# A change to a kernel

A Trainium2 kernel in raw Bass. Each change is traced through the code before it is run; then its result is given, and at the end why.

## The inputs

From the reference program:

~~~python
kernel_name = 'mk_adj_ffn_d2_adj_r2_b71f40'
~~~

The reference program's inputs, by name, type and shape:

~~~text
x: float32 [32, 256, 128]
adj: float32 [32, 256, 256]
L0_gnn_w_se: float32 [3, 128]
L0_gnn_b_se: float32 [3]
L0_gnn_conv1_w: float32 [128, 128, 1]
L0_gnn_bn1_g: float32 [128]
L0_gnn_bn1_b: float32 [128]
L0_gnn_bn1_m: float32 [128]
L0_gnn_bn1_v: float32 [128]
L0_gnn_conv2_w: float32 [128, 128, 17]
L0_gnn_bn2_g: float32 [128]
L0_gnn_bn2_b: float32 [128]
L0_gnn_bn2_m: float32 [128]
L0_gnn_bn2_v: float32 [128]
L0_gnn_w_msg: float32 [128, 128]
L0_gnn_b_msg: float32 [128]
L0_gnn_w_ih: float32 [384, 256]
L0_gnn_b_ih: float32 [384]
L0_gnn_w_hh: float32 [384, 128]
L0_gnn_b_hh: float32 [384]
L0_ffn_W_in: float32 [128, 644]
L0_ffn_conv_w: float32 [384, 4]
L0_ffn_conv_b: float32 [384]
L0_ffn_dt_bias: float32 [4]
L0_ffn_A_log: float32 [4]
L0_ffn_D: float32 [4]
L0_ffn_norm_w: float32 [256]
L0_ffn_W_out: float32 [256, 128]
L0_ffn_W_lin: float32 [128, 128]
L0_ffn_b_lin: float32 [128]
L1_gnn_weight: float32 [128, 128]
L1_gnn_bias: float32 [128]
L1_ffn_router_w: float32 [8, 128]
L1_ffn_w1: float32 [8, 341, 128]
L1_ffn_w2: float32 [8, 128, 341]
L1_ffn_w3: float32 [8, 341, 128]
~~~

## The kernel

This version passes the check below. Parts that the changes do not touch are left out, as marked.

~~~python
from contextlib import ExitStack
import concourse.bass as bass
from concourse import mybir
F32 = mybir.dt.float32
F32R = mybir.dt.float32r
ACT = mybir.ActivationFunctionType
ALU = mybir.AluOpType
AX = mybir.AxisListType
P = 128
BS = 32
N = 256
T = 4
G = 2
S = T * P
STEPS = BS * N // S
NT = STEPS * T
# ... lines 17 to 23 left out
    def live(self):
        return not isinstance(self.t, int) or 0 <= self.t < self.steps
# ... lines 26 to 34 left out
def need(eng, sem, count):
    if isinstance(count, int) and count <= 0:
        return
    eng.wait_ge(sem, count)
# ... lines 39 to 51 left out
class Phase:
# ... lines 53 to 58 left out
    def sb(self, name, shape, dt=F32):
        return self.ctx.enter_context(self.nc.sbuf_tensor(self.name + name, shape, dt))
    def pair(self, name, shape):
        return Pair(self.sb(name + "_hi", shape, F32R), self.sb(name + "_lo", shape, F32R))
    def psum(self, name, shape):
        return self.ctx.enter_context(self.nc.psum_tensor(self.name + name, shape, F32))
# ... lines 65 to 87 left out
def gnn_phase(nc, x_dram, adjT_dram, adj_dram, w, X, norm, eye):
    TAPS = 17
# ... lines 90 to 92 left out
    MS = M + EVEN - 1
# ... lines 94 to 97 left out
    with ExitStack() as ctx:
# ... lines 99 to 115 left out
        minus_half = sb("minus_half", [P, 4])
# ... lines 117 to 119 left out
        stats = sb("stats", [P, 2, T, 6])
# ... lines 121 to 126 left out
        xs = pair("xs", [P, 2, S])
# ... lines 128 to 130 left out
        hs = pair("hs", [P, G, MS])
# ... lines 132 to 178 left out
        stats_done, mv_done, veps_done, rstd_done = sem("stats_done"), sem("mv_done"), sem("veps_done"), sem("rstd_done")
# ... lines 180 to 187 left out
        dist_done, exp_done, masked, A_split = (sem(s) for s in ("dist_done", "exp_done", "masked", "A_split"))
        conv2_done, v_ready, xc_hi_f, xc_split = (sem(s) for s in ("conv2_done", "v_ready", "xc_hi_f", "xc_split"))
        nmp_done, nmp_hi, nmp_split = sem("nmp_done"), sem("nmp_hi"), sem("nmp_split")
        ghn_done, gh_ready, r_done, z_done, n_done = (sem(s) for s in ("ghn_done", "gh_ready", "r_done", "z_done", "n_done"))
        tr_ready, tz_ready, rg_ready, u_ready, tn_ready, d_ready, g_ready, hT_ready = (
            sem(s) for s in ("tr_ready", "tz_ready", "rg_ready", "u_ready", "tn_ready", "d_ready", "g_ready", "hT_ready"))
        back_done, x_updated = sem("back_done"), sem("x_updated")
# ... lines 195 to 218 left out
        def _(pool):
# ... lines 220 to 242 left out
            def body(s):
# ... lines 244 to 247 left out
                if isinstance(s.t, int) and s.t == 0:
                    pool.wait_ge(w_in[CONV2], 16)
                    taps = stages[CONV2][:].rearrange("p (k d) -> p k d", k=TAPS)
# ... lines 251 to 272 left out
        def _(act):
# ... lines 274 to 282 left out
            def body(s):
# ... lines 284 to 343 left out
                if b.live():
                    act.wait_ge(r_done, b.t + 1)
                    need(act, rg_ready, b.t)
                    act.activation(tr[:], p_r[:], ACT.Tanh, bias=scales[:, 4:5], scale=0.5).then_inc(tr_ready, 1)
                    act.wait_ge(z_done, b.t + 1)
                    need(act, g_ready, b.t)
                    act.activation(tz[:], p_z[:], ACT.Tanh, bias=scales[:, 5:6], scale=0.5).then_inc(tz_ready, 1)
                    act.wait_ge(u_ready, b.t + 1)
                    need(act, hT_ready, b.t)
                    act.activation(tn[:], n_arg[:], ACT.Tanh, bias=vecs[:, B_IH + 2:B_IH + 3]).then_inc(tn_ready, 1)
                if s.live():
                    act.wait_ge(dist_done, s.t + 1)
                    need(act, masked, s.t)
                    act.activation(E[:], p_dist[:], ACT.Exp).then_inc(exp_done, 1)
                    act.wait_ge(rows_in[s.p], 16 * (s.u + 1))
                    for j in range(T):
                        need(act, deg_done, T * s.t + j - 1)
                        act.activation(summed[:, j % 2], adj[:, s.p, j], ACT.Copy, accum_out=norm[:, 0, bass.ds(s.t * T + j, 1)]).then_inc(deg_done, 1)
            run_steps(act, body, 1)
        @block.vector
        def _(dve):
            def body(s):
# ... lines 366 to 379 left out
                if b.live():
                    dve.wait_ge(exp_done, b.t + 1)
                    dve.wait_ge(adj_in[b.p], 16 * (b.u + 1))
                    dve.tensor_tensor(Am[:], E[:], adjT[:, b.p], ALU.mult).then_inc(masked, 1)
                    dve.wait_ge(masked, b.t + 1)
# ... lines 385 to 409 left out
                if a.live():
                    dve.wait_ge(x_hi_f, 2 * (a.t + 1))
                    need(dve, n_done, a.t - 1)
                    dve.tensor_tensor(xs.lo[:, a.p], p_xT[:], xs.hi[:, a.p].bitcast(F32), ALU.subtract).then_inc(x_split, 1)
# ... lines 414 to 421 left out
                if c.live():
                    dve.wait_ge(back_done, c.t + 1)
                    xt = X[:, bass.ts(c.t, T), :].rearrange("p t d -> p (t d)")
                    dve.tensor_tensor(xt, xt, p_back, ALU.add).then_inc(x_updated, 1)
# ... lines 426 to 455 left out
                if b.live():
# ... lines 457 to 459 left out
                    if c.live():
                        dve.wait_ge(x_updated, c.t + 1)
                        need(dve, next_norm, c.t)
                    dve.scalar_tensor_tensor(out=v[:], in0=tr[:], scalar=1.0, in1=gh[:], op0=ALU.add, op1=ALU.mult).then_inc(rg_ready, 1)
                if c.live():
                    if not b.live():
                        dve.wait_ge(x_updated, c.t + 1)
                        need(dve, next_norm, c.t)
                    for j in range(T):
                        dve.bn_stats(next_stats[:, j, :], X[:, c.t * T + j, :]).then_inc(next_stats_done, 1)
# ... lines 470 to 476 left out
                if c.live():
                    if not b.live():
                        dve.wait_ge(next_stats_done, T * (c.t + 1))
                    for j in range(T):
                        dve.bn_aggr(next_mv[:, j, :], next_stats[:, j, :]).then_inc(next_mv_done, 1)
                    dve.wait_ge(next_mv_done, T * (c.t + 1))
                    dve.tensor_copy(norm[:, 1:3, bass.ds(c.t * T, T)], next_mv[:].rearrange("p t k -> p k t")).then_inc(next_norm, 1)
            run_steps(dve, body, 3)
        @block.tensor
        def _(pe):
            pe.wait_ge(eye_in, 16)
            def body(s):
# ... lines 489 to 560 left out
                if b.live():
                    pe.wait_ge(xc_split, b.t + 1)
                    pe.wait_ge(nmp_split, b.t + 1)
                    for k, (bank, done) in enumerate(((p_r, r_done), (p_z, z_done), (p_n, n_done))):
# ... lines 565 to 571 left out
HEADS = 4
HD = 64
DI = HEADS * HD
DS = 64
XBC = DI + 2 * DS
TAPS = 4
DT, NEG_CUM = 0, 1
def mamba_weights(nc, ctx, w):
    shapes = {
        "w_in": ([P, DI + XBC], w["W_in_zx"]),
        "w_outT": ([P, DI], w["W_outT"]),
# ... lines 583 to 585 left out
        "never": ([P, P], w["never"]),
        "b_lin": ([P, P], spread(w["b_lin"])),
    }
    return {name: (ctx.enter_context(nc.sbuf_tensor("m_" + name, shape, F32)), src) for name, (shape, src) in shapes.items()}
def mamba_phase(nc, w, next_weights, X, XT, table, norm, inv, cum_dram, eye):
# ... lines 591 to 597 stand in the diff
        w_in, w_outT, w_lin, vecs, D, never, b_lin = (next_weights[name][0] for name in ("w_in", "w_outT", "w_lin", "vecs", "D", "never", "b_lin"))
        w_dt = sb("w_dt", [P, SEQ_ROWS + P])
        per_row = sb("per_row", [P, 2])
        A_pos = sb("A_pos", [P, 1])
        ones_row = sb("ones_row", [P, N])
        dt_, dA, cum_ = (sb(s, [P, N]) for s in ("dt", "dA", "cum_rows"))
        w_out = sb("w_out", [P, 2, P])
        minus_half, ones, eps = sb("minus_half", [P, T]), sb("ones", [P, 1]), sb("eps", [P, 1])
        cum = sb("cum", [P, 2, HEADS, S])
        late = sb("late", [P, 2, HEADS, G, P])
        c_ = sb("c", [P, 2, 3, G, N])
        xs = sb("xs", [P, 3, 2, S])
        zs = sb("zs", [P, 3, 2, S])
        Bt, Ct = sb("Bt", [DS, 2, S]), sb("Ct", [DS, 2, S])
        xdt = sb("xdt", [P, 2, T, DI])
        dec = sb("dec", [P, G, HEADS, NB])
        W = sb("W", [P, 2, G, HEADS, NB])
        skip = sb("skip", [P, 2, P])
        y2 = sb("y2", [P, 2, 2, S])
        sq = sb("sq", [P, 2, S])
        sqs = sb("sqs", [P, S])
        ms, rs = sb("ms", [P, 2, T]), sb("rs", [P, 2, T])
        stats = sb("stats", [P, T, 6])
        xn = y2[:].rearrange("p a k s -> p (a k s)")[:, 0:3 * S].rearrange("p (b t d) -> p b t d", b=3, t=T)
        logs, rough, vr, vrr = (sqs[:, k * P:(k + 1) * P].rearrange("p (k t) -> p k t", k=2) for k in range(4))
        absu, e_, l_, u_ = (sq[:, k // 2, k % 2 * N:(k % 2 + 1) * N] for k in range(4))
        p_x = ph.psum("p_x", [P, 3, S])
        p_zY = ph.psum("p_zY", [P, 2, S])
        p_hG = ph.psum("p_hG", [P, 2, S])
# ... lines 627 to 632 stand in the diff
        p_turned = [bank.rearrange("p (c d) -> p c d", c=2) for bank in (p_hG[:, 0, 0:N], p_o[:, N:2 * N])]
        names = ("cleared rows_in next_loaded eps_ready ones_ready logs_done rough_done chain inv_ready xn_ready xT_done XT_ready dt_done A_ready "
                 "abs_ready e_ready l_ready u_ready dt_ready dA_ready cum_ready turned_done table_ready written "
                 "consts w2_done w2_ready x_done first_tap taps z_done zs_ready xs_ready B_ready C_ready xh_done xdt_ready G_done "
                 "masked first_late late_biased late_ready dec_ready W_ready Y_done y2_ready sq_ready sqs_ready ss_done ms_ready rs_ready out_done biased x_updated skip_ready stats_done mv_done")
# ... lines 638 to 647 stand in the diff
        def _(sp):
            sp.dma_start(per_row[:], w["dt_rows"]).then_inc(q["rows_in"], 16)
            sp.wait_ge(q["cleared"], 1)
            sp.dma_start(w_dt[:, SEQ_ROWS:P], w["W_dt"]).then_inc(q["rows_in"], 16)
            for dst, src in next_weights.values():
                sp.dma_start(dst[:], src).then_inc(q["next_loaded"], 16)
            sp.wait_ge(q["cum_ready"], 1)
            sp.dma_start(cum_dram.rearrange("h (j l) -> j h l", l=N), cum_[:]).then_inc(q["written"], 16)
# ... lines 656 to 662 stand in the diff
            pool.memset(eps[:], EPS).then_inc(q["eps_ready"], 1)
            pool.memset(w_dt[:], 0.0).then_inc(q["cleared"], 1)
            pool.memset(ones_row[:], 1.0).then_inc(q["ones_ready"], 1)
            pool.memset(minus_half[:], -0.5).then_inc(q["consts"], 1)
            pool.memset(ones[:], 1.0).then_inc(q["consts"], 1)
            pool.wait_ge(q["consts"], 2)
# ... lines 669 to 680 stand in the diff
                    pool.tensor_tensor(rows[:, :, :, 0], rows[:, :, :, 0], triangle, ALU.add).then_inc(q["masked"], 1)
                    if s:
                        pool.wait_ge(q["table_ready"], 4)
                        pool.tensor_tensor(late[:, s % 2], rows[:, :, :, 1], late_bias(s), ALU.add).then_inc(q["late_biased"], 1)
                        pool.wait_ge(q["late_biased"], s)
                        pool.tensor_tensor(late[:, s % 2], late[:, s % 2], triangle, ALU.add).then_inc(q["late_ready"], 1)
                    for half in range(2):
# ... lines 688 to 696 stand in the diff
            act.wait_ge(q["eps_ready"], 1)
            act.activation(logs[:], norm[:, 0:3:2], ACT.Ln, bias=eps[:, 0:1]).then_inc(q["logs_done"], 1)
            act.wait_ge(q["logs_done"], 1)
            act.activation(rough[:], logs[:], ACT.Exp, scale=-0.5).then_inc(q["rough_done"], 1)
            act.wait_ge(q["rows_in"], 16 * 2)
            act.activation(A_pos[:], per_row[:, 1:2], ACT.Exp).then_inc(q["A_ready"], 1)
            def first_taps(s):
                for k in range(3):
                    act.wait_ge(q["x_done"], 3 * s + k + 1)
                    last_tap = k * TAPS + TAPS - 1
                    act.activation(c_[:, s % 2, k], p_x[:, k].rearrange("p (g n) -> p g n", g=G), ACT.Identity, scale=vecs[:, last_tap:last_tap + 1],
                                   bias=vecs[:, 3 * TAPS + k:3 * TAPS + k + 1]).then_inc(q["first_tap"], 1)
            for s in range(STEPS):
# ... lines 710 to 712 left out
            act.activation(absu[:], p_dt, ACT.Abs, bias=per_row[:, 0:1]).then_inc(q["abs_ready"], 1)
            act.wait_ge(q["abs_ready"], 1)
            act.activation(e_[:], absu[:], ACT.Exp, scale=-1.0).then_inc(q["e_ready"], 1)
            act.wait_ge(q["e_ready"], 1)
            act.activation(l_[:], e_[:], ACT.Ln, bias=1.0).then_inc(q["l_ready"], 1)
            act.wait_ge(q["next_loaded"], 16 * len(next_weights))
            first_taps(0)
            act.wait_ge(q["w2_done"], 1)
            for k in range(2):
                act.activation(w_out[:, k, :], p_w2[:, k], ACT.Copy, scale=vecs[:, 15 + k:16 + k]).then_inc(q["w2_ready"], 1)
            pieces = table[:].rearrange("p (j c) k h -> p k c j h", c=2)
            act.wait_ge(q["turned_done"], 1)
# ... lines 725 to 771 stand in the diff
            dve.wait_ge(q["rough_done"], 1)
            dve.scalar_tensor_tensor(out=vr[:], in0=norm[:, 0:3:2], scalar=EPS, in1=rough[:], op0=ALU.add, op1=ALU.mult).then_inc(q["chain"], 1)
            dve.wait_ge(q["chain"], 1)
            dve.scalar_tensor_tensor(out=vrr[:], in0=vr[:], scalar=-0.5, in1=rough[:], op0=ALU.mult, op1=ALU.mult).then_inc(q["chain"], 1)
# ... lines 776 to 778 left out
            for s in range(STEPS):
                need(dve, q["xT_done"], s - 2)
                for j in range(T):
                    t = s * T + j
                    dve.tensor_scalar(xn[:, s % 3, j, :], X[:, t, :], norm[:, 1, t:t + 1], inv[:, 1, t:t + 1], ALU.subtract, ALU.mult).then_inc(q["xn_ready"], 1)
            def later_taps(s):
                for tap in range(TAPS - 1):
                    shift = TAPS - 1 - tap
                    for k in range(3):
                        if tap == 0:
                            dve.wait_ge(q["first_tap"], 3 * s + k + 1)
                        else:
                            dve.wait_ge(q["taps"], 9 * s + 3 * (tap - 1) + k + 1)
                        out = c_[:, s % 2, k, :, shift:]
                        x = p_x[:, k].rearrange("p (g n) -> p g n", g=G)[:, :, 0:N - shift]
                        dve.scalar_tensor_tensor(out=out, in0=x, scalar=vecs[:, k * TAPS + tap:k * TAPS + tap + 1], in1=out, op0=ALU.mult, op1=ALU.add).then_inc(q["taps"], 1)
            dve.wait_ge(q["next_loaded"], 16 * len(next_weights))
            for k in range(2):
                dve.tensor_scalar(skip[:, k], eye[:], D[:, k:k + 1], None, ALU.mult).then_inc(q["skip_ready"], 1)
# ... lines 798 to 802 left out
            dve.wait_ge(q["dt_ready"], 1)
            dve.wait_ge(q["A_ready"], 1)
            dve.tensor_scalar(dA[:], dt_[:], A_pos[:, 0:1], -1.0, ALU.mult, ALU.mult).then_inc(q["dA_ready"], 1)
            dve.wait_ge(q["dA_ready"], 1)
# ... lines 807 to 856 stand in the diff
                xT = XT[:, s * S:(s + 1) * S]
                for k in range(3):
                    pe.matmul(p_x[:, k], w_in[:, DI + k * P:DI + (k + 1) * P], xT, start=True, stop=True).then_inc(q["x_done"], 1)
            for i in range(STEPS + 1):
                s, b = i, i - 1
                if live(s):
                    pe.wait_ge(q["xn_ready"], T * (s + 1))
                    need(pe, q["XT_ready"], s - 2)
                    for j in range(T):
                        last = pe.transpose(p_xT[s % 3][:, j * P:(j + 1) * P], xn[:, s % 3, j, :], eye[:])
                    last.then_inc(q["xT_done"], 1)
                if live(b):
# ... lines 869 to 871 left out
                    for g in range(G):
                        j = b * G + g
                        last = pe.matmul(p_dt, w_dt[:, SEQ_ROWS - HEADS * j:SEQ_ROWS - HEADS * j + P], XT[:, j * N:(j + 1) * N], start=j == 0, stop=j == BS - 1)
# ... lines 875 to 881 left out
            pe.wait_ge(q["XT_ready"], STEPS)
            for k in range(2):
                last = pe.matmul(p_zY[:, k], w_in[:, k * P:(k + 1) * P], XT[:, 0:S], start=True, stop=True)
            last.then_inc(q["z_done"], 1)
            def turn(src, k):
                for c in range(2):
                    last = pe.transpose(p_turned[k][:, c], src[:, c * P:(c + 1) * P], eye[:])
                last.then_inc(q["turned_done"], 1)
# ... lines 890 to 898 stand in the diff
                    x_product(s)
                    if s == 1:
                        pe.wait_ge(q["cum_ready"], 1)
                        turn(cum_, NEG_CUM)
                    need(pe, q["zs_ready"], s)
                    need(pe, q["y2_ready"], s - 2)
                    for k in range(2):
                        last = pe.matmul(p_zY[:, k], w_in[:, k * P:(k + 1) * P], xT, start=True, stop=True)
# ... lines 907 to 959 stand in the diff
TOPK = 2
H = 341
HP = H + 1
CH = [(0, P), (P, P), (2 * P, H - 2 * P)]
PASS = NT + EX
RUN = PASS - 1
# ... lines 966 to 978 left out
def dispatch_phase(nc, w, X, norm, dinv, rows, source, words, filled, pad_at, nothing, experts, adjT_dram, sorted_dram, eye):
# ... lines 980 to 984 left out
    TG = GROUP * T
    PICK, DEST = TAKE, TAKE + 1
    KE = TOPK * EX
    END = STEPS + DEST + 1
    w1, w3, w2 = experts
    with ExitStack() as ctx:
        ph = Phase(nc, ctx, "c_")
        sb, sem = ph.sb, ph.sem
        weight, bias = sb("weight", [P, P]), sb("bias", [P, P])
        router, rev = sb("router", [P, EX]), sb("rev", [P, EX])
        before, ones = sb("before", [P, P]), sb("ones", [P, P])
# ... lines 996 to 1006 left out
        scale, shift = sb("scale", [P, 2, T]), sb("shift", [P, 2, T])
        eps = sb("eps", [P, 1])
        xs = sb("xs", [P, 2, T, P])
# ... lines 1010 to 1014 left out
        m1, m2, f1, f2, z, den, gate, e2 = (sb(s, [P, TG]) for s in ("m1", "m2", "f1", "f2", "z", "den", "gate", "e2"))
# ... lines 1016 to 1039 left out
        def live(s):
            return 0 <= s < STEPS
# ... lines 1042 to 1049 left out
        def _(sp):
            def load(i):
                sp.dma_start(adjT[:, i % ADJ], adjT_dram[i * G:(i + 1) * G].rearrange("g (a m) n -> m g a n", m=P)).then_inc(adjT_in[i % ADJ], 16)
            load(0)
            sp.dma_start(bias[:], spread(w["gcn_b"])).then_inc(q["bias_in"], 16)
# ... lines 1055 to 1078 left out
        def _(pool):
            pool.memset(ones[:], 1.0).then_inc(q["early"], 1)
            pool.memset(eps[:], EPS).then_inc(q["early"], 1)
# ... lines 1082 to 1090 left out
            for i in range(END + 1):
                for s in range(2 * i, min(2 * i + 2, STEPS)):
                    pool.wait_ge(q["xs_ready"], T * (i + 1))
                    tt = slice(s * T, (s + 1) * T)
                    pool.tensor_tensor(rows[:, tt, RES:RES + P], X[:, tt, :], bb, ALU.add).then_inc(q["biased"], 1)
# ... lines 1096 to 1112 left out
        def _(act):
            act.preload_act_table_set("natural_log_exp_and_others")
            act.wait_ge(q["early"], 2)
            act.activation(logs1[:], norm[:, 2], ACT.Ln, bias=eps[:, 0:1]).then_inc(q["logs1_done"], 1)
            act.wait_ge(q["logs1_done"], 1)
            act.activation(rough1[:], logs1[:], ACT.Exp, scale=-0.5).then_inc(q["rough1_done"], 1)
            for i in range(END):
                s, a, c, e, f = i - XS, i - AGG, i - NORM2, i - COPY2, i - TAKE
                if live(c):
                    act.wait_ge(q["mv2_done"], T * (c + 1))
                    need(act, q["rough_done"], c)
                    act.activation(logs[:], mv[:, c % 2, :, 1], ACT.Ln, bias=eps[:, 0:1]).then_inc(q["logs_done"], 1)
                    act.wait_ge(q["logs_done"], c + 1)
                    need(act, q["scale_ready"], c)
                    act.activation(rough[:], logs[:], ACT.Exp, scale=-0.5).then_inc(q["rough_done"], 1)
# ... lines 1128 to 1136 left out
                if live(s):
                    need(act, q["agg_done"], s - 1)
                    act.wait_ge(q["norm1_ready"], 2)
                    for j in range(T):
                        t = s * T + j
                        act.activation(xs[:, s % 2, j], X[:, t], ACT.Identity, bias=shift1[:, t:t + 1], scale=scale1[:, t:t + 1]).then_inc(q["xs_ready"], 1)
# ... lines 1143 to 1151 left out
                if live(c):
                    act.wait_ge(q["shift_ready"], c + 1)
                    for j in range(T):
                        t = c * T + j
                        act.activation(rows[:, t, XN:XN + P], rows[:, t, RES:RES + P], ACT.Identity, bias=shift[:, c % 2, j:j + 1], scale=scale[:, c % 2, j:j + 1]).then_inc(q["xn2_ready"], 1)
                n, half = group(i - PICK)
                if n is not None and half == GROUP - 1:
                    need(act, q["gates_ready"], 2 * n)
                    act.wait_ge(q["gaps_ready"], 2 * n + 1)
                    act.activation(ex[:], gap[:], ACT.Exp).then_inc(q["ex_ready"], 1)
                    act.wait_ge(q["gaps_ready"], 2 * n + 2)
                    act.activation(e2[:], m2[:], ACT.Exp).then_inc(q["ex_ready"], 1)
# ... lines 1164 to 1166 left out
        def _(dve):
# ... lines 1168 to 1181 left out
            dve.scalar_tensor_tensor(out=shift1[:], in0=norm[:, 1], scalar=-1.0, in1=scale1[:], op0=ALU.mult, op1=ALU.mult).then_inc(q["norm1_ready"], 1)
            for i in range(END):
                u, c = i - OUT, i - NORM2
                if live(c):
# ... lines 1186 to 1189 left out
                    dve.scalar_tensor_tensor(out=scale[:, c % 2], in0=vrr[:], scalar=1.5, in1=rough[:], op0=ALU.add, op1=ALU.mult).then_inc(q["scale_ready"], 1)
                    dve.wait_ge(q["scale_ready"], c + 1)
                    dve.scalar_tensor_tensor(out=shift[:, c % 2], in0=mv[:, c % 2, :, 0], scalar=-1.0, in1=scale[:, c % 2], op0=ALU.mult, op1=ALU.mult).then_inc(q["shift_ready"], 1)
                if live(u):
                    dve.wait_ge(q["biased"], u + 1)
                    dve.wait_ge(q["out_done"], u + 1)
# ... lines 1196 to 1201 left out
                    for j in range(T):
                        dve.wait_ge(q["updated"], u * T + j + 1)
                        dve.bn_stats(stats2[:, u % 2, j, :], rows[:, u * T + j, RES:RES + P]).then_inc(q["stats2_done"], 1)
# ... lines 1205 to 1315 left out
def expert_phase(nc, source, words, filled, pad_at, nothing, experts, sorted_dram, out_dram, eye):
# ... lines 1317 to 1320 left out
    with ExitStack() as ctx:
# ... lines 1322 to 1336 left out
        def live(t):
            return 0 <= t < TICKS and t % (RUN + DRAIN) < RUN
# ... lines 1339 to 1348 left out
        def _(sp):
            for t in filter(live, range(TICKS)):
# ... lines 1351 to 1359 left out
                if u == 0 and k:
                    real = sp.value_load(filled[0:1, 0:1], min_val=NT, max_val=RUN)
                    late = [p for p in range(XG) if sends(p, NT) < sends(p, RUN)]
# ... lines 1363 to 1461 left out
def build(nc, ins, out_dram, scratch):
    with ExitStack() as ctx:
        X = ctx.enter_context(nc.sbuf_tensor("x_tokens", [P, NT, P], F32))
        eye = ctx.enter_context(nc.sbuf_tensor("eye", [P, P], F32))
        norm = ctx.enter_context(nc.sbuf_tensor("norm", [P, 3, NT], F32))
# ... lines 1467 to 1469 left out
        with ExitStack() as table_ctx:
            XT = table_ctx.enter_context(nc.sbuf_tensor("xT_all", [P, NT * P], F32))
            table = table_ctx.enter_context(nc.sbuf_tensor("table", [P, NT, 2, HEADS], F32))
# ... lines 1473 to 1475 left out
        nothing = ctx.enter_context(nc.sbuf_tensor("nothing", [P, ROW], F32))
# ... lines 1477 to 1532 left out
    scratch = {"cum": nc.dram_tensor("cum_scratch", (HEADS, BS * N), F32, kind="Internal").ap(),
               "sorted0": nc.dram_tensor("sorted0_scratch", (ROWS, ROW), F32, kind="Internal").ap(),
               "sorted1": nc.dram_tensor("sorted1_scratch", (ROWS, ROW), F32, kind="Internal").ap()}
# ... lines 1536 to 1538 left out
~~~

## The check

Each version is built for the chip and then run in the instruction-level simulator with its race detector on. The run must end, and the outputs must be finite and agree with the reference within bounds. A version can fail by a data race, a semaphore race, a deadlock, NaN or inf, wrong values, a read of memory that it has not written, or a refusal by the build. The simulator fills memory that was never written with NaN and refuses most reads of bytes that still belong to an earlier tile. The race detector takes semaphore waits and drains, with what follows from them, as order. Queue order serves between TensorE's matmuls and transposes, except in the row-tile case below; on another engine it does not order a compute instruction's write after an earlier compute instruction's read, whatever the distance. It also counts as data races, when nothing orders them, two engines on one PSUM bank and 32-partition quadrant, reads included; two matmuls from different row tiles of one tiling mode into one bank and quadrant; and two Pool instructions in which different Q7 cores both read or both write the same 16 partitions, the cores being counted from each operand's start partition. A wait on an engine's compute instruction covers its earlier compute instructions. Most reads of SBUF or PSUM bytes last written under another tensor's name are refused, padding included.

## Change 1, to the kernel above

~~~diff
--- before.py
+++ after.py
@@ -591,7 +591,7 @@
     SILU, DEC, W_LAG, Y_LAG, GATED, OUT, UPDATE = 1, 1, 2, 2, 3, 4, 5
     NB = 3 * P
     SEQ_ROWS = P - HEADS
-    DECS = G * HEADS + 1
+    LATE = G * HEADS
     with ExitStack() as ctx:
         ph = Phase(nc, ctx, "m_")
         sb, sem = ph.sb, ph.sem
@@ -627,6 +627,9 @@
         p_o = ph.psum("p_o", [P, S])
         p_xh = p_hG[:].rearrange("p a b -> p (a b)").rearrange("p (t d) -> p t d", t=T)
         p_ss = p_zY[:, 0, 0:T]
+        p_last_o = {STEPS - 4: p_x[:, 2], STEPS - 3: p_o, STEPS - 2: p_x[:, 2], STEPS - 1: p_o}
+        p_last_ss = {STEPS - 4: p_ss, STEPS - 3: p_hG[:, 0, 0:T], STEPS - 2: p_hG[:, 1, 0:T], STEPS - 1: p_hG[:, 0, 0:T]}
+        p_last_Y = p_x[:, 0:2]
         p_xT = [p_hG[:, 0], p_hG[:, 1], p_zY[:, 0]]
         p_w2 = p_zY[:, 1, 0:2 * P].rearrange("p (k d) -> p k d", k=2)
         p_dt = p_o[:, 0:N]
@@ -638,10 +641,12 @@
         q = {s: sem(s) for s in names.split()}
         cum_in = [sem(f"cum_in{p}") for p in range(2)]
         block = ctx.enter_context(nc.Block())
-        END = STEPS + UPDATE
+        LAST = STEPS - 1
         triangle = never[:].rearrange("p (a b l) -> p a b l", a=1, b=1).broadcast_to([P, HEADS, G, P])
         def live(s):
             return 0 <= s < STEPS
+        def dec_count(s):
+            return 2 * LATE + (LATE + 1) * s
         def late_bias(s):
             return table[:, s * T + 1:s * T + T:2, NEG_CUM].rearrange("p g (h a) -> p h g a", a=1).broadcast_to([P, HEADS, G, P])
         @block.sync
@@ -656,7 +661,7 @@
             sp.wait_ge(q["next_loaded"], 16 * len(next_weights))
             sp.wait_ge(q["written"], 16)
             for s in range(STEPS):
-                need(sp, q["dec_ready"], DECS * (s - 1))
+                need(sp, q["dec_ready"], dec_count(s - 2) if s > 1 else 0)
                 sp.dma_start(cum[:, s % 2], cum_dram[:, s * S:(s + 1) * S].partition_broadcast(P)).then_inc(cum_in[s % 2], 16)
         @block.gpsimd
         def _(pool):
@@ -669,12 +674,18 @@
             pool.wait_ge(q["next_loaded"], 16 * len(next_weights))
             pool.wait_ge(q["xn_ready"], NT)
             bb = b_lin[:].rearrange("p (a d) -> p a d", a=1).broadcast_to([P, 2, P])
-            for i in range(END):
+            def half_squares(o):
+                pool.wait_ge(q["sq_ready"], o + 1)
+                need(pool, q["ss_done"], o)
+                pool.tensor_tensor(sqs[:], sq[:, 0], sq[:, 1], ALU.add).then_inc(q["sqs_ready"], 1)
+            def root(o):
+                need(pool, q["x_updated"], T * (o - 1))
+                pool.wait_ge(q["ms_ready"], o + 1)
+                pool.tensor_tensor(rs[:, o % 2], ms[:, o % 2], minus_half[:], ALU.pow).then_inc(q["rs_ready"], 1)
+            for i in range(STEPS):
                 s, o = i, i - OUT
                 if live(o):
-                    pool.wait_ge(q["sq_ready"], o + 1)
-                    need(pool, q["ss_done"], o)
-                    pool.tensor_tensor(sqs[:], sq[:, 0], sq[:, 1], ALU.add).then_inc(q["sqs_ready"], 1)
+                    half_squares(o)
                 if live(s):
                     pool.wait_ge(cum_in[s % 2], 16 * (s // 2 + 1))
                     rows = cum[:, s % 2].rearrange("p h (g b l) -> p h g b l", g=G, b=2)
@@ -688,9 +699,15 @@
                         xt = X[:, s * T + 2 * half:s * T + 2 * half + 2, :]
                         pool.tensor_tensor(xt, xt, bb, ALU.add).then_inc(q["biased"], 1)
                 if live(o):
-                    need(pool, q["x_updated"], T * (o - 1))
-                    pool.wait_ge(q["ms_ready"], o + 1)
-                    pool.tensor_tensor(rs[:, o % 2], ms[:, o % 2], minus_half[:], ALU.pow).then_inc(q["rs_ready"], 1)
+                    root(o)
+            half_squares(LAST - 3)
+            root(LAST - 3)
+            half_squares(LAST - 2)
+            root(LAST - 2)
+            half_squares(LAST - 1)
+            root(LAST - 1)
+            half_squares(LAST)
+            root(LAST)
         @block.scalar
         def _(act):
             act.preload_act_table_set("natural_log_exp_and_others")
@@ -725,47 +742,69 @@
             for c in range(2):
                 act.activation(pieces[:, DT, c], p_turned[DT][:, c].rearrange("p (j h) -> p j h", h=HEADS), ACT.Copy).then_inc(q["table_ready"], 1)
             act.preload_act_table(ACT.Silu)
-            for i in range(END):
+            def silus(d):
+                cc = c_[:, d % 2].rearrange("p k g n -> p k (g n)")
+                act.wait_ge(q["taps"], 9 * (d + 1))
+                need(act, q["Y_done"], d - 2)
+                need(act, q["xh_done"], d - 2)
+                act.activation(xs[:, d % 3], cc[:, 0:2], ACT.Silu).then_inc(q["xs_ready"], 1)
+                need(act, q["G_done"], d - 1)
+                act.activation(Bt[:, d % 2], cc[0:DS, 2], ACT.Silu).then_inc(q["B_ready"], 1)
+                act.activation(Ct[:, d % 2], cc[DS:P, 2], ACT.Silu).then_inc(q["C_ready"], 1)
+            def means(o, p_of):
+                act.wait_ge(q["ss_done"], o + 1)
+                need(act, q["rs_ready"], o - 1)
+                act.activation(ms[:, o % 2], p_of, ACT.Identity, scale=1.0 / DI, bias=eps[:, 0:1]).then_inc(q["ms_ready"], 1)
+            def decays(d):
+                act.wait_ge(q["table_ready"], 4)
+                act.wait_ge(q["masked"], d + 1)
+                need(act, q["W_ready"], 2 * d)
+                for g in range(G):
+                    for h in range(HEADS):
+                        act.activation(dec[:, g, h, 0:N], cum[:, d % 2, h, g * N:(g + 1) * N], ACT.Exp,
+                                       bias=table[:, d * T + 2 * g, NEG_CUM, h:h + 1]).then_inc(q["dec_ready"], 1)
+                if d:
+                    act.wait_ge(q["late_ready"], d)
+                    act.activation(dec[:, :, :, N:NB], late[:, d % 2].rearrange("p h g l -> p g h l"), ACT.Exp).then_inc(q["dec_ready"], 1)
+                else:
+                    act.wait_ge(q["first_late"], 1)
+                    for g in range(G):
+                        for h in range(HEADS):
+                            act.activation(dec[:, g, h, N:NB], late[:, 0, h, g], ACT.Exp,
+                                           bias=table[:, 2 * g + 1, NEG_CUM, h:h + 1]).then_inc(q["dec_ready"], 1)
+            def squares(y):
+                need(act, q["sqs_ready"], y)
+                act.wait_ge(q["y2_ready"], y + 1)
+                act.activation(sq[:], y2[:, y % 2], ACT.Square).then_inc(q["sq_ready"], 1)
+            for i in range(STEPS):
                 s, d, y, o = i, i - DEC, i - GATED, i - OUT
                 if live(d):
-                    cc = c_[:, d % 2].rearrange("p k g n -> p k (g n)")
-                    act.wait_ge(q["taps"], 9 * (d + 1))
-                    need(act, q["Y_done"], d - 2)
-                    need(act, q["xh_done"], d - 2)
-                    act.activation(xs[:, d % 3], cc[:, 0:2], ACT.Silu).then_inc(q["xs_ready"], 1)
-                    need(act, q["G_done"], d - 1)
-                    act.activation(Bt[:, d % 2], cc[0:DS, 2], ACT.Silu).then_inc(q["B_ready"], 1)
-                    act.activation(Ct[:, d % 2], cc[DS:P, 2], ACT.Silu).then_inc(q["C_ready"], 1)
-                if live(s):
-                    need(act, q["C_ready"], s - 1)
-                    if s:
-                        first_taps(s)
-                    act.wait_ge(q["z_done"], s + 1)
-                    need(act, q["y2_ready"], s - 2)
-                    act.activation(zs[:, s % 3], p_zY[:], ACT.Silu).then_inc(q["zs_ready"], 1)
+                    silus(d)
+                need(act, q["C_ready"], s - 1)
+                if s:
+                    first_taps(s)
+                act.wait_ge(q["z_done"], s + 1)
+                need(act, q["y2_ready"], s - 2)
+                act.activation(zs[:, s % 3], p_zY[:], ACT.Silu).then_inc(q["zs_ready"], 1)
                 if live(o):
-                    act.wait_ge(q["ss_done"], o + 1)
-                    need(act, q["rs_ready"], o - 1)
-                    act.activation(ms[:, o % 2], p_ss, ACT.Identity, scale=1.0 / DI, bias=eps[:, 0:1]).then_inc(q["ms_ready"], 1)
+                    means(o, p_ss)
                 if d == 0:
                     act.wait_ge(q["turned_done"], 2)
                     for c in range(2):
                         act.activation(pieces[:, NEG_CUM, c], p_turned[NEG_CUM][:, c].rearrange("p (j h) -> p j h", h=HEADS), ACT.Copy, scale=-1.0).then_inc(q["table_ready"], 1)
                 if live(d):
-                    act.wait_ge(q["table_ready"], 4)
-                    act.wait_ge(q["masked"], d + 1)
-                    need(act, q["W_ready"], 2 * d)
-                    for g in range(G):
-                        for h in range(HEADS):
-                            act.activation(dec[:, g, h, 0:N], cum[:, d % 2, h, g * N:(g + 1) * N], ACT.Exp,
-                                           bias=table[:, d * T + 2 * g, NEG_CUM, h:h + 1]).then_inc(q["dec_ready"], 1)
-                    act.wait_ge(q["first_late"], 2)
-                    need(act, q["late_ready"], d)
-                    act.activation(dec[:, :, :, N:NB], late[:, d % 2].rearrange("p h g l -> p g h l"), ACT.Exp).then_inc(q["dec_ready"], 1)
+                    decays(d)
                 if live(y):
-                    need(act, q["sqs_ready"], y)
-                    act.wait_ge(q["y2_ready"], y + 1)
-                    act.activation(sq[:], y2[:, y % 2], ACT.Square).then_inc(q["sq_ready"], 1)
+                    squares(y)
+            silus(LAST)
+            means(LAST - 3, p_last_ss[LAST - 3])
+            decays(LAST)
+            squares(LAST - 2)
+            means(LAST - 2, p_last_ss[LAST - 2])
+            squares(LAST - 1)
+            means(LAST - 1, p_last_ss[LAST - 1])
+            squares(LAST)
+            means(LAST, p_last_ss[LAST])
         @block.vector
         def _(dve):
             dve.wait_ge(q["eps_ready"], 1)
@@ -807,50 +846,66 @@
             dve.wait_ge(q["ones_ready"], 1)
             dve.tensor_tensor_scan(out=cum_[:], data0=ones_row[:], data1=dA[:], initial=0.0, op0=ALU.mult, op1=ALU.add).then_inc(q["cum_ready"], 1)
             later_taps(0)
-            for i in range(END):
+            def gate(y, p_from):
+                dve.wait_ge(q["Y_done"], y + 1)
+                dve.wait_ge(q["zs_ready"], y + 1)
+                need(dve, q["out_done"], y - 1)
+                need(dve, q["sq_ready"], y - 1)
+                dve.tensor_tensor(y2[:, y % 2], p_from, zs[:, y % 3], ALU.mult).then_inc(q["y2_ready"], 1)
+            def scan_matrix(v):
+                dve.wait_ge(q["dec_ready"], dec_count(v))
+                dve.wait_ge(q["G_done"], v + 1)
+                need(dve, q["Y_done"], v - 1)
+                for g in range(G):
+                    gm = p_hG[:, g, 0:NB].rearrange("p (a n) -> p a n", a=1).broadcast_to([P, HEADS, NB])
+                    dve.tensor_tensor(W[:, v % 2, g], dec[:, g], gm, ALU.mult).then_inc(q["W_ready"], 1)
+            def scaled_x(d):
+                dve.wait_ge(q["table_ready"], 2)
+                dve.wait_ge(q["xh_done"], d + 1)
+                need(dve, q["Y_done"], d - 1)
+                dt = table[:, d * T:(d + 1) * T, DT].rearrange("p t (h a) -> p t h a", a=1).broadcast_to([P, T, HEADS, HD])
+                dve.tensor_tensor(xdt[:, d % 2].rearrange("p t (h e) -> p t h e", h=HEADS), p_xh.rearrange("p t (h e) -> p t h e", h=HEADS), dt, ALU.mult).then_inc(q["xdt_ready"], 1)
+            def update(u, p_from):
+                dve.wait_ge(q["rs_ready"], u + 1)
+                dve.wait_ge(q["biased"], 2 * (u + 1))
+                dve.wait_ge(q["out_done"], u + 1)
+                for j in range(T):
+                    xt = X[:, u * T + j, :]
+                    dve.scalar_tensor_tensor(out=xt, in0=p_from[:, j * P:(j + 1) * P], scalar=rs[:, u % 2, j:j + 1], in1=xt,
+                                             op0=ALU.mult, op1=ALU.add).then_inc(q["x_updated"], 1)
+                for j in range(T):
+                    dve.wait_ge(q["x_updated"], u * T + j + 1)
+                    dve.bn_stats(stats[:, j], X[:, u * T + j, :]).then_inc(q["stats_done"], 1)
+                for j in range(T):
+                    dve.wait_ge(q["stats_done"], u * T + j + 1)
+                    dve.bn_aggr(norm[:, 1:3, u * T + j], stats[:, j]).then_inc(q["mv_done"], 1)
+            for i in range(STEPS):
                 s, d, v, y, u = i, i - DEC, i - W_LAG, i - GATED, i - UPDATE
                 if live(y):
-                    dve.wait_ge(q["Y_done"], y + 1)
-                    dve.wait_ge(q["zs_ready"], y + 1)
-                    need(dve, q["out_done"], y - 1)
-                    need(dve, q["sq_ready"], y - 1)
-                    dve.tensor_tensor(y2[:, y % 2], p_zY[:], zs[:, y % 3], ALU.mult).then_inc(q["y2_ready"], 1)
+                    gate(y, p_zY[:])
                 if live(v):
-                    dve.wait_ge(q["dec_ready"], DECS * (v + 1))
-                    dve.wait_ge(q["G_done"], v + 1)
-                    need(dve, q["Y_done"], v - 1)
-                    for g in range(G):
-                        gm = p_hG[:, g, 0:NB].rearrange("p (a n) -> p a n", a=1).broadcast_to([P, HEADS, NB])
-                        dve.tensor_tensor(W[:, v % 2, g], dec[:, g], gm, ALU.mult).then_inc(q["W_ready"], 1)
+                    scan_matrix(v)
                 if live(u):
-                    dve.wait_ge(q["rs_ready"], u + 1)
-                    dve.wait_ge(q["biased"], 2 * (u + 1))
-                    dve.wait_ge(q["out_done"], u + 1)
-                    for j in range(T):
-                        xt = X[:, u * T + j, :]
-                        dve.scalar_tensor_tensor(out=xt, in0=p_o[:, j * P:(j + 1) * P], scalar=rs[:, u % 2, j:j + 1], in1=xt,
-                                                 op0=ALU.mult, op1=ALU.add).then_inc(q["x_updated"], 1)
-                    for j in range(T):
-                        dve.wait_ge(q["x_updated"], u * T + j + 1)
-                        dve.bn_stats(stats[:, j], X[:, u * T + j, :]).then_inc(q["stats_done"], 1)
-                    for j in range(T):
-                        dve.wait_ge(q["stats_done"], u * T + j + 1)
-                        dve.bn_aggr(norm[:, 1:3, u * T + j], stats[:, j]).then_inc(q["mv_done"], 1)
-                if live(s) and s:
+                    update(u, p_o)
+                if s:
                     later_taps(s)
                 if live(d):
-                    dve.wait_ge(q["table_ready"], 2)
-                    dve.wait_ge(q["xh_done"], d + 1)
-                    need(dve, q["Y_done"], d - 1)
-                    dt = table[:, d * T:(d + 1) * T, DT].rearrange("p t (h a) -> p t h a", a=1).broadcast_to([P, T, HEADS, HD])
-                    dve.tensor_tensor(xdt[:, d % 2].rearrange("p t (h e) -> p t h e", h=HEADS), p_xh.rearrange("p t (h e) -> p t h e", h=HEADS), dt, ALU.mult).then_inc(q["xdt_ready"], 1)
+                    scaled_x(d)
                 if d == 0:
                     dve.wait_ge(cum_in[0], 16)
                     rows = cum[:, 0].rearrange("p h (g b l) -> p h g b l", g=G, b=2)
                     dve.tensor_tensor(late[:, 0], rows[:, :, :, 1], triangle, ALU.add).then_inc(q["first_late"], 1)
-                    dve.wait_ge(q["first_late"], 1)
-                    dve.wait_ge(q["table_ready"], 4)
-                    dve.tensor_tensor(late[:, 0], late[:, 0], late_bias(0), ALU.add).then_inc(q["first_late"], 1)
+            gate(LAST - 2, p_zY[:])
+            scan_matrix(LAST - 1)
+            update(LAST - 4, p_o)
+            scaled_x(LAST)
+            scan_matrix(LAST)
+            gate(LAST - 1, p_zY[:])
+            update(LAST - 3, p_last_o[LAST - 3])
+            update(LAST - 2, p_last_o[LAST - 2])
+            gate(LAST, p_last_Y)
+            update(LAST - 1, p_last_o[LAST - 1])
+            update(LAST, p_last_o[LAST])
         @block.tensor
         def _(pe):
             def x_product(s):
@@ -890,9 +945,50 @@
             pe.wait_ge(q["dt_ready"], 1)
             turn(dt_, DT)
             pe.wait_ge(q["consts"], 2)
-            for i in range(END):
+            def gated_product(o, p_to):
+                pe.wait_ge(q["y2_ready"], o + 1)
+                for j in range(T):
+                    for k in range(2):
+                        last = pe.matmul(p_to[:, j * P:(j + 1) * P], y2[:, o % 2, k, j * P:(j + 1) * P], w_out[:, k, :], start=k == 0, stop=k == 1)
+                last.then_inc(q["out_done"], 1)
+            def square_sums(o, p_to):
+                pe.wait_ge(q["sqs_ready"], o + 1)
+                for j in range(T):
+                    last = pe.matmul(p_to[:, j:j + 1], sqs[:, j * P:(j + 1) * P], ones[:], start=True, stop=True)
+                last.then_inc(q["ss_done"], 1)
+            def turned_x(d):
+                need(pe, q["W_ready"], 2 * d)
+                pe.wait_ge(q["xs_ready"], d + 1)
+                for j in range(T):
+                    for k in range(2):
+                        last = pe.transpose(p_xh[:, j, k * P:(k + 1) * P], xs[:, d % 3, k, j * P:(j + 1) * P], eye[:])
+                last.then_inc(q["xh_done"], 1)
+            def scan(v, p_to):
+                pe.wait_ge(q["W_ready"], 2 * (v + 1))
+                pe.wait_ge(q["xdt_ready"], v + 1)
+                pe.wait_ge(q["xs_ready"], v + 1)
+                pe.wait_ge(q["skip_ready"], 2)
+                for g in range(G):
+                    for h in range(HEADS):
+                        k, p0 = h // 2, h % 2 * HD
+                        hs = slice(h * HD, (h + 1) * HD)
+                        l0 = g * N
+                        pe.matmul(p_to[p0:p0 + HD, k, l0:l0 + N], skip[:, k, p0:p0 + HD], xs[:, v % 3, k, l0:l0 + N], start=True, stop=False)
+                        pe.matmul(p_to[p0:p0 + HD, k, l0:l0 + N], xdt[:, v % 2, 2 * g, hs], W[:, v % 2, g, h, 0:N], start=False, stop=False)
+                        last = pe.matmul(p_to[p0:p0 + HD, k, l0 + P:l0 + N], xdt[:, v % 2, 2 * g + 1, hs], W[:, v % 2, g, h, N:NB], start=False, stop=True)
+                last.then_inc(q["Y_done"], 1)
+            def state_product(d):
+                pe.wait_ge(q["xdt_ready"], d + 1)
+                pe.wait_ge(q["B_ready"], d + 1)
+                pe.wait_ge(q["C_ready"], d + 1)
+                for g in range(G):
+                    l0 = g * N
+                    pe.matmul(p_hG[:, g, 0:N], Bt[:, d % 2, l0:l0 + P], Ct[:, d % 2, l0:l0 + N], start=True, stop=True)
+                    last = pe.matmul(p_hG[:, g, N:NB], Bt[:, d % 2, l0 + P:l0 + N], Ct[:, d % 2, l0 + P:l0 + N], start=True, stop=True)
+                last.then_inc(q["G_done"], 1)
+            for i in range(STEPS):
                 s, d, v, o = i, i - DEC, i - Y_LAG, i - OUT
-                if live(s) and s:
+                if s:
                     xT = XT[:, s * S:(s + 1) * S]
                     need(pe, q["taps"], 9 * s)
                     need(pe, q["first_tap"], 3 * s)
@@ -907,53 +1003,41 @@
                     last.then_inc(q["z_done"], 1)
                 if live(o):
                     need(pe, q["x_updated"], T * o)
-                    pe.wait_ge(q["y2_ready"], o + 1)
-                    for j in range(T):
-                        for k in range(2):
-                            last = pe.matmul(p_o[:, j * P:(j + 1) * P], y2[:, o % 2, k, j * P:(j + 1) * P], w_out[:, k, :], start=k == 0, stop=k == 1)
-                    last.then_inc(q["out_done"], 1)
-                    pe.wait_ge(q["zs_ready"], min(s + 1, STEPS))
-                    need(pe, q["y2_ready"], min(s - 2, STEPS))
-                    pe.wait_ge(q["sqs_ready"], o + 1)
-                    for j in range(T):
-                        last = pe.matmul(p_ss[:, j:j + 1], sqs[:, j * P:(j + 1) * P], ones[:], start=True, stop=True)
-                    last.then_inc(q["ss_done"], 1)
+                    gated_product(o, p_o)
+                    pe.wait_ge(q["zs_ready"], s + 1)
+                    square_sums(o, p_ss)
                 if live(d):
                     if d == 0:
                         pe.wait_ge(q["table_ready"], 2)
-                    need(pe, q["W_ready"], 2 * d)
-                    pe.wait_ge(q["xs_ready"], d + 1)
-                    for j in range(T):
-                        for k in range(2):
-                            last = pe.transpose(p_xh[:, j, k * P:(k + 1) * P], xs[:, d % 3, k, j * P:(j + 1) * P], eye[:])
-                    last.then_inc(q["xh_done"], 1)
+                    turned_x(d)
                 if live(v):
-                    pe.wait_ge(q["zs_ready"], min(s + 1, STEPS))
+                    pe.wait_ge(q["zs_ready"], s + 1)
                     need(pe, q["y2_ready"], v)
                     if live(o):
                         pe.wait_ge(q["ms_ready"], o + 1)
-                    pe.wait_ge(q["W_ready"], 2 * (v + 1))
-                    pe.wait_ge(q["xdt_ready"], v + 1)
-                    pe.wait_ge(q["xs_ready"], v + 1)
-                    pe.wait_ge(q["skip_ready"], 2)
-                    for g in range(G):
-                        for h in range(HEADS):
-                            k, p0 = h // 2, h % 2 * HD
-                            hs = slice(h * HD, (h + 1) * HD)
-                            l0 = g * N
-                            pe.matmul(p_zY[p0:p0 + HD, k, l0:l0 + N], skip[:, k, p0:p0 + HD], xs[:, v % 3, k, l0:l0 + N], start=True, stop=False)
-                            pe.matmul(p_zY[p0:p0 + HD, k, l0:l0 + N], xdt[:, v % 2, 2 * g, hs], W[:, v % 2, g, h, 0:N], start=False, stop=False)
-                            last = pe.matmul(p_zY[p0:p0 + HD, k, l0 + P:l0 + N], xdt[:, v % 2, 2 * g + 1, hs], W[:, v % 2, g, h, N:NB], start=False, stop=True)
-                    last.then_inc(q["Y_done"], 1)
+                    scan(v, p_zY)
                 if live(d):
-                    pe.wait_ge(q["xdt_ready"], d + 1)
-                    pe.wait_ge(q["B_ready"], d + 1)
-                    pe.wait_ge(q["C_ready"], d + 1)
-                    for g in range(G):
-                        l0 = g * N
-                        pe.matmul(p_hG[:, g, 0:N], Bt[:, d % 2, l0:l0 + P], Ct[:, d % 2, l0:l0 + N], start=True, stop=True)
-                        last = pe.matmul(p_hG[:, g, N:NB], Bt[:, d % 2, l0 + P:l0 + N], Ct[:, d % 2, l0 + P:l0 + N], start=True, stop=True)
-                    last.then_inc(q["G_done"], 1)
+                    state_product(d)
+            pe.wait_ge(q["taps"], 9 * STEPS)
+            gated_product(LAST - 3, p_last_o[LAST - 3])
+            pe.wait_ge(q["y2_ready"], LAST - 1)
+            square_sums(LAST - 3, p_last_ss[LAST - 3])
+            turned_x(LAST)
+            pe.wait_ge(q["x_updated"], T * (LAST - 3))
+            gated_product(LAST - 2, p_last_o[LAST - 2])
+            state_product(LAST)
+            pe.wait_ge(q["ms_ready"], LAST - 2)
+            scan(LAST - 1, p_zY)
+            pe.wait_ge(q["W_ready"], 2 * STEPS)
+            square_sums(LAST - 2, p_last_ss[LAST - 2])
+            scan(LAST, p_last_Y)
+            pe.wait_ge(q["x_updated"], T * (LAST - 2))
+            gated_product(LAST - 1, p_last_o[LAST - 1])
+            square_sums(LAST - 1, p_last_ss[LAST - 1])
+            pe.wait_ge(q["x_updated"], T * (LAST - 1))
+            gated_product(LAST, p_last_o[LAST])
+            pe.wait_ge(q["ms_ready"], LAST - 1)
+            square_sums(LAST, p_last_ss[LAST])
 BF16 = mybir.dt.bfloat16
 I32 = mybir.dt.int32
 EX = 8
~~~

### Trace

1. Hunks in order.
   - `DECS` becomes `LATE = 8`.
   - Three PSUM maps are added: `p_last_o`, `p_last_ss`, `p_last_Y`. They lie over the banks of `p_x`, `p_o`, `p_zY` and `p_hG`.
   - `END` becomes `LAST`, and `dec_count` is added.
   - SP's wait before reloading `cum` is rewritten.
   - Pool gets helpers and a straight-line drain (`sqs`, `rs`).
   - ACT gets helpers and a drain. `decays(0)` takes the late bias through eight activations.
   - DVE gets helpers and a drain. The second `first_late` instruction and its waits go.
   - PE gets helpers and a drain. `min(...)` disappears from the waits, and the `y2_ready` wait in front of the square sums goes.

2. Trip coverage. `STEPS` = 16 and `LAST` = 15.
   - PE's loop covers s to 15, d to 14, v to 13, o to 11. The drain adds o 12–15, d 15, v 14–15.
   - DVE's loop covers y to 12, v to 13, u to 10, d to 14. The drain adds gates 13–15, matrices 14–15, x 15, updates 11–15.
   - ACT's loop covers d to 14, y to 12, o to 11. The drain adds silus 15, decays 15, squares 13–15, means 12–15.
   - Pool's loop covers o to 11, and the drain adds 12–15. Every index occurs once.

3. `dec_ready` counts. `decays(0)` increments 8 times in the first loop and 8 times for late, giving 16 = `dec_count(0)`. Each later d adds 8 + 1, so `dec_count(15)` = 16 + 135 = 151, which is also the total issued. SP at s=2 waits 16 and at s=15 waits `dec_count(13)` = 133, which is the full decays of the slot's last user. The counts agree.

4. Does `late[:, 0]` lose its bias or its protection? `late_bias(0)` picks table entries 1:4:2, that is 1 and 3. The activation uses `table[:, 2 * g + 1, NEG_CUM, h:h + 1]`, the same entries, as a [P, 1] fp32 bias, which ScalarE takes. ACT waits `table_ready` 4 and `first_late` 1 beforehand. Pool rewrites `late[:, 0]` at s=2 after `cum_in[0]` reaches 32. That DMA waited `dec_ready` 16, after all eight reads. DVE's read of `cum[:, 0]` precedes `first_late`, so the same chain covers it and also orders the second `cum_in[0]` increment after DVE's wait.

5. Removed `y2_ready` wait. In the loop the z product ahead of `square_sums` already waits `need(pe, q["y2_ready"], s - 2)`, and `zs_ready` s+1 stands between. The `p_zY` readers are covered.

6. PE drain, first part.
   - `taps` 144 means DVE has read all of `p_x`. Each tap-0 waited `first_tap`, so ACT's reads are covered too. `gated_product(12)` may then write `p_x[:, 2]`; it waits `y2_ready` 13.
   - `y2_ready` 14 is gate(13), which read Y13 out of `p_zY`. Gate(13) needs `Y_done` 14, `out_done` 12 and `sq_ready` 12, all produced by the loops. Square sums 12 then write `p_zY` bank 0. Means(11) had finished by `ms_ready` 12, waited for before scan(13).
   - `turned_x(15)` waits `W_ready` 30, so matrix 14 has read `p_hG`, and `xs_ready` 16. Silus(15) needs `Y_done` 13, `xh_done` 13 and `G_done` 14, all available.
   - `x_updated` 48 is update(11) finished with `p_o`; gated(13) writes there.
   - `state_product(15)` waits `xdt_ready` 16, so `p_xh` has been read. `scaled_x(15)` itself needs `xh_done` 16, already issued.

7. Could scan(14) overwrite sums that means(12) still reads? `pe.wait_ge(q["ms_ready"], LAST - 2)` is 13, exactly means(12). Y13 was read by `y2_ready` 14. That closes both banks.

8. Square sums 13 write `p_hG` bank 0 behind `W_ready` 32, when matrix 15 has read both banks. Matrix 15 needs `dec_ready` 151 and `G_done` 16, and decays(15) needs `W_ready` 30, so there is no cycle. Sums 14 use bank 1 and means(13) reads bank 0, which are different banks. Sums 15 return to bank 0 after `ms_ready` 14 = means(13).

9. Scan(15) writes `p_x` banks 0 and 1, while update(12) may read bank 2. The earlier readers of banks 0 and 1 ended by `taps` 144. Each group opens with start on its own 64 partitions and closes before the next group on them, so a bank-wide clear of written bits harms no open group; the Trainium skill's PSUM page gives that extent. Gate(15) reads [P, 2, S] after `Y_done` 16.

10. Output banks: gated(14) re-enters `p_x[:, 2]` after `x_updated` 52 = update(12). Gated(15) re-enters `p_o` after 56 = update(13). Updates read `p_last_o` under the same keys as the writes. Means likewise read the matching `p_last_ss`.

11. Does the drain lock up?
    - Sums 13 need `sqs_ready` 14, from half_squares(13), after root(12). Root(12) needs `ms_ready` 13, from sums 12, already issued.
    - `x_updated` 52 needs gate(14), which needs `Y_done` 15 = scan(14), earlier on PE. Update(12) also needs `rs_ready` 13.
    - Sums 14 need squares(14), behind means(13), which needs `ss_done` 14 from sums 13.
    - `x_updated` 56 needs `rs_ready` 14: root(13) with `ms_ready` 14 and `x_updated` 48.
    - Gated(15) needs gate(15): `out_done` 14, `Y_done` 16, `sq_ready` 14.
    - Sums 15 need squares(15), after means(14): `ss_done` 15.
    - Root(14) needs `x_updated` 52 and root(15) needs 56. Everything advances.

12. SBUF slots in back-to-back updates. `stats[:, j]` is rewritten by update(u+1) after its wait on `x_updated`, a DVE instruction issued behind update(u)'s `bn_aggr`; that wait covers it. `y2[:, 1]` at gate(15) waits `out_done` 14 and `sq_ready` 14, both readers of y=13. `sq` is rewritten after `sqs_ready`, `sqs` after `ss_done`, `ms` after `rs_ready`, and `rs` after `x_updated`, each at the right count. `zs` slot 0 (s=15) followed `y2_ready` 13. `xs` slot 0 followed `Y_done` 13.

13. Legality: PE writes only PSUM, Pool touches only SBUF, and no product exceeds a bank. The new names are views of existing tensors, indexed as APs already are elsewhere. `biased` reaches 32 inside Pool's loop. No printed line still uses the removed `END` or `DECS` in this phase.

14. Forecast: no fault is found. The riskiest new access is sums 12 and scan(14) alternating in `p_zY` bank 0, closed by `y2_ready` 14 and `ms_ready` 13. Next is scan(15) in `p_x`, closed by `taps` 144. The version should pass.

Verdict before the run: it passes the check (chance of passing: 91 in 100).

### Result

The version passed the check. It also gave the right result on a Trainium2 chip.

## Why change 1 passed

A near version failed with a data race:

~~~text
PsumBankConflict: PSUM bank conflict (core 0): PE WRITE(m_p_zY) and the earlier DVE READ(m_p_zY) both use PSUM bank 3, partitions 0-31, and nothing orders them: the earlier instruction is DVE instruction #1070 and engine PE is only synchronized with DVE instructions through #1069.
Prior Instruction I-4234 : DVE TensorTensor wait:S[m_sq_ready]>=12 out=[dt.float32@m_y2_set+1024:[[2048, 128], [1, 1024]]] in=[dt.float32@m_p_zY_set:[[1024, 128], [1, 1024]], dt.float32@m_zs_set+1024:[[3072, 128], [1, 1024]]] op=AluOpType.mult  update:S[m_y2_ready]++1
[cut]
~~~

From that version to this one:

~~~diff
--- before.py
+++ after.py
@@ -1021,4 +1021,5 @@
             pe.wait_ge(q["taps"], 9 * STEPS)
             gated_product(LAST - 3, p_last_o[LAST - 3])
+            pe.wait_ge(q["y2_ready"], LAST - 1)
             square_sums(LAST - 3, p_last_ss[LAST - 3])
             turned_x(LAST)
@@ -1026,5 +1027,4 @@
             gated_product(LAST - 2, p_last_o[LAST - 2])
             state_product(LAST)
-            pe.wait_ge(q["y2_ready"], LAST - 1)
             pe.wait_ge(q["ms_ready"], LAST - 2)
             scan(LAST - 1, p_zY)
~~~

The tight place is the PE drain's reuse of `p_zY`. `gate(LAST - 2, p_zY[:])` reads Y13 from both of its banks, and `square_sums(LAST - 3, p_last_ss[LAST - 3])` then writes `p_ss`, which is `p_zY[:, 0, 0:T]`. Only `pe.wait_ge(q["y2_ready"], LAST - 1)`, value 14, puts that read before the write. `pe.wait_ge(q["ms_ready"], LAST - 2)`, value 13, then holds scan(14) until the sums of 12 have been read.

The near version had the same `y2_ready` line, but ahead of `scan(LAST - 1, p_zY)`; that line and the equal wait inside `gated_product(LAST - 2, p_last_o[LAST - 2])` both came after the square sums. Its message names the DVE read: the wait `m_sq_ready>=12` and the `m_y2_set+1024` slot fit gate(13), whose increment makes `y2_ready` 14. The PE write is not named by index; it is likely square_sums(12), the one `p_zY` write that the moved line newly guards. PE was ordered only through DVE instruction #1069, one short of #1070.

The deciding rule is in the message, and the Trainium skill's PSUM page agrees: a TensorE write and a VectorE read on one bank and quadrant need ordering. The passing version also gave the right result on the chip; the near version on a chip is not run.

The trace in hindsight. The forecast was right. Step 6 decided it: it put `y2_ready` 14, gate(13)'s read of Y13, in front of square sums 12 in `p_zY` bank 0, and step 14 named that bank as the riskiest access. Step 7 added `ms_ready` 13 for means(12). The recount gives the same values: `dec_count(15)` 151, `x_updated` 48, 52 and 56 for updates 11, 12 and 13, and `ms_ready` 14 for means(13). The pass agrees with step 11 that the drain does not lock up, and with step 9 on scan(15) in `p_x`. No step rested on left-out lines or on a guess.

To carry over. When a pipelined loop's tail is unrolled and its PSUM banks are reassigned, check for each write that the wait on the bank's last reader stands before the first write to that bank, small writes such as square sums included, and not only before the next large one.
